# Transformer block: cross-attention, quantised convolutional feed-forward, second cross-attention, mixture of experts

A Trainium2 kernel in raw Bass, and a series of changes to it. Each change is traced through the code, then its result is given.

The kernel handles 64 sequences as 16 groups of four and overlaps five stages: in one period, stages n, a, b, d and c work on five successive groups. Within a period each compute engine takes its steps in the order of its own string in `TURNS`, while the SP program issues the loads of inputs, the copies of keys from `qkht` into `kbd` and the stores of results. Buffers are fixed SBUF and PSUM tensors, most of them single. Cumulative semaphores order the engines: `Signal.at(g, k)` gives the count `g * self.per + k` that a step of group g waits for. On the vector engine, dependent small operations are linked by `Chain`, which waits after each one.

## The inputs

The reference program's inputs, by name, type and shape:

~~~text
x: float32 [64, 128, 128]
ctx_1024: float32 [64, 120, 128]
L0_xattn_Wq: float32 [128, 128]
L0_xattn_bq: float32 [128]
L0_xattn_Wkv: float32 [128, 256]
L0_xattn_bkv: float32 [256]
L0_xattn_Wproj: float32 [128, 128]
L0_xattn_bproj: float32 [128]
L0_xattn_gq: float32 [8]
L0_xattn_gk: float32 [8]
L0_ffn_w1: float32 [512, 128]
L0_ffn_conv_w: float32 [512, 1, 3]
L0_ffn_conv_b: float32 [512]
L0_ffn_w2: float32 [128, 512]
L1_xattn_w1_w: float32 [128, 128]
L1_xattn_w1_b: float32 [128]
L1_xattn_w2_w: float32 [128, 256]
L1_xattn_w2_b: float32 [128]
L1_ffn_gate_w: float32 [128, 8]
L1_ffn_Wg: float32 [8, 128, 256]
L1_ffn_Wu: float32 [8, 128, 256]
L1_ffn_Wd: float32 [8, 256, 128]
~~~

## The kernel

This version passes the check below. Parts that the changes do not touch are left out, as marked.

~~~python
from contextlib import ExitStack
import concourse.bass as bass
from concourse import mybir
F32 = mybir.dt.float32
F16 = mybir.dt.float16
BF16 = mybir.dt.bfloat16
I32 = mybir.dt.int32
ALU = mybir.AluOpType
ACT = mybir.ActivationFunctionType
AX = mybir.AxisListType
B, S, SC, D = 64, 128, 120, 128
GB = 4
NG = B // GB
T = GB * S
H = 16
HD = D // H
HQ = 4
NQ = H // HQ
HID = 512
KB = HID // 128
E, I = 8, 256
SIDE = (2, 4, 6)
NU = E * I // 128
EPS_LN, EPS_RMS, CLIP = 1e-5, 1e-6, 1e-5
MAGIC = 12582912.0
RSQRT_SEED = 1597463007.0
WSCALE = 64.0
LINKS_N, LINKS_A, LINKS_B, LINKS_D = 11, 16, 31, 27
class Signal:
    def __init__(self, sem, per):
        self.sem, self.per = sem, per
    def at(self, g, k=1):
        return g * self.per + k
TURNS = {
    "pe": ("accbaaacccccbbccabcadbcbcbabbcdcacdacaccabcacabcadadaaacacbaacccbaabcbcaaadcaacbdacaacbaca"
           "ccabaadcaacbccacbnaabcccacbccbaadcababcadad"),
    "act": ("accbccaccbabcaacaccabbdcccbdbacccadacacacbcaacaabdaacacabacdbccacababadabaccdbabcadaaccacb"
            "baaccaacaanccabcabacccbaccbccabaacbdaaddcab"),
    "dve": ("abccacbccacccbabadcbcbabcccaaccdabacccbaabaccdaccadacaabadacaccbabaccacaaababaccdbaaacbcac"
            "candabadcccaabcacbaabaacabccdcbacacbcbacdad"),
    "pool": ("cdbbbcacccbcbcabbdcbacccdcaccaabaabcaadcadacabadcacacaaaccaaaacbbbcccaabaaaaccaaaacdbbbcbc"
             "ndcabacbacccdaaadaccbacabaacccaabcaccccacdb"),
}
def build_program(nc, x, ctx, ctx_t, wq, bq, wkv, bkv, wproj, bproj, gq, gk, w1t, conv_w, conv_b,
                  w2t, aw1t, aw1b, aw2t, aw2b, gate, wg, wu, wd, ident, out):
    stack = ExitStack()
    with stack:
        def sb(name, shape, dt=F32):
            return stack.enter_context(nc.sbuf_tensor(name, shape, dt))
        def signal(name, per=1):
            return Signal(stack.enter_context(nc.semaphore(name)), per)
# ... lines 52 to 56 left out
        wmean = sb("wmean", [128, 2])
        winv = sb("winv", [128, 2])
        cw_s, cb_s = sb("cw_s", [128, KB, 3]), sb("cb_s", [128, KB])
        aw1_s, aw1b_s, aw2_s = sb("aw1_s", [128, D]), sb("aw1b_s", [128, 1]), sb("aw2_s", [128, 2, D])
        gate_f = sb("gate_f", [128, E])
        gate_h, gate_l = sb("gate_h", [128, E], F16), sb("gate_l", [128, E], F16)
        wg_h, wg_l, wu_h, wu_l = (sb(n, [128, E * I], F16) for n in ("wg_h", "wg_l", "wu_h", "wu_l"))
        wd_s = sb("wd_s", [128, NU, D])
        id_f, id_h = sb("id_f", [128, 128]), sb("id_h", [128, 128], F16)
        ones = sb("ones", [128, 128])
        magic, unmagic = sb("magic", [128, 1]), sb("unmagic", [128, 1])
        xin, xres, xres_b = (sb(n, [128, GB, D]) for n in ("xin", "xres", "xres_b"))
        ctxt_a = sb("ctxt_a", [128, GB, SC])
        xn1, xn1t = sb("xn1", [128, GB, D]), sb("xn1t", [128, T])
        qb, kb = sb("qb", [128, GB, D]), sb("kb", [128, GB, D])
        qsq, ksq = sb("qsq", [128, GB, D]), sb("ksq", [128, GB, D])
        ms, rr = sb("ms", [128, 2, GB * H]), sb("rr", [128, 2, GB * H])
        root = sb("root", [128, 2, GB * H])
        nt = sb("nt", [128, 2, GB * H])
        q_st = sb("q_st", [128, GB, H, 32], F16)
        k_st = sb("k_st", [128, GB, H, 32], F16)
        q_hi, k_hi = sb("q_hi", [128, GB, D], F16), sb("k_hi", [128, GB, D], F16)
        v_st = sb("v_st", [128, GB, H, HD + 1])
        qkht = sb("qkht", [128, GB * (S + SC)], F16)
        kbd = sb("kbd", [128, GB, H, SC], F16)
        st_t = sb("st_t", [128, NQ * (S + SC)], F16)
        probs = sb("probs", [128, HQ, NQ, S])
        w1_f, w2_f = probs[:, 0, :, :].rearrange("p n s -> p (n s)"), probs[:, 1, :, :]
        o_t = sb("o_t", [128, HQ * S])
        rden = sb("rden", [128, HQ, NQ])
        o_n, on_t = sb("o_n", [128, GB, D]), sb("on_t", [128, T])
        x1 = sb("x1", [128, GB, D])
        stats = sb("stats", [128, 3, GB, 6])
        mv = sb("mv", [128, 3, GB, 2])
        lnd, lnr, lnt, lnv, lnm = (sb(n, [128, 3, GB]) for n in ("lnd", "lnr", "lnt", "lnv", "lnm"))
# ... lines 92 to 108 left out
        xn3t, bft = sb("xn3t", [128, T]), sb("bft", [128, T])
        nmax1 = sb("nmax1", [128, GB])
        p1, p1n = sb("p1", [128, GB, SC]), sb("p1n", [128, GB, SC])
        l1, rl1 = sb("l1", [128, GB]), sb("rl1", [128, GB])
        p1t, oct_ = sb("p1t", [128, T]), sb("oct_", [128, T])
        x3 = sb("x3", [128, GB, D])
        gmax, gsum = sb("gmax", [128, GB]), sb("gsum", [128, GB])
        gsub, gexp = sb("gsub", [128, GB, E]), sb("gexp", [128, GB, E])
        x4h, x4l = sb("x4h", [128, T], F16), sb("x4l", [128, T], F16)
        aff = sb("aff", [128, 2, GB, E])
        tg = sb("tg", [128, 2, T])
        gw, us, hu = (sb(n, [128, 3, T]) for n in ("gw", "us", "hu"))
        acc, acc2 = sb("acc", [128, GB, D]), sb("acc2", [128, GB, D])
        side = sb("side", [128, 2, GB, D])
        pa = stack.enter_context(nc.psum_tensor("pa", [128, 4, 512], F32))
        pb = stack.enter_context(nc.psum_tensor("pb", [128, 512], F32))
        pg = stack.enter_context(nc.psum_tensor("pg", [128, 512], F32))
        pu = stack.enter_context(nc.psum_tensor("pu", [128, 512], F32))
        py = stack.enter_context(nc.psum_tensor("py", [128, GB, D], F32))
        BM, BO = 2, 3
# ... lines 129 to 192 left out
        block = stack.enter_context(nc.Block())
        def later(g):
            return not (isinstance(g, int) and g == 0)
        def periods(eng, body):
            body(0, None, None, None, None)
            body(1, 0, None, None, None)
            body(2, 1, 0, None, None)
            body(3, 2, 1, 0, None)
            body(4, 3, 2, 1, 0)
            for i in range(5, NG):
                body(i, i - 1, i - 2, i - 3, i - 4)
            body(None, NG - 1, NG - 2, NG - 3, NG - 4)
            body(None, None, NG - 1, NG - 2, NG - 3)
            body(None, None, None, NG - 1, NG - 2)
            body(None, None, None, None, NG - 1)
        a_steps = ["xn1t", "qkv", "rms", "rms_k", "rms_q", "qkht"] + [("max", 0, c) for c in range(4)]
        a_steps.append(("stacks", 0))
        for t in range(GB):
            steps = [("scores", t, 0), ("max", t + 1, 0), ("scores", t, 1), ("values", t, 0), ("max", t + 1, 1),
# ... lines 212 to 225 left out
        def run_turns(engine, n, a, b, d, c, do_a, do_b, do_c):
            groups = {"n": n, "a": a, "b": b, "d": d, "c": c}
            do = {"n": do_a, "a": do_a, "b": do_b, "d": do_b, "c": do_c}
            steps = {stage: iter(stage_steps[stage]) for stage in groups}
            for stage in TURNS[engine]:
                step = next(steps[stage])
                if groups[stage] is not None:
                    do[stage](step, groups[stage])
        def split_head(ap):
            return ap.rearrange("p t (h d) -> p t h d", h=H)
        def nth(e):
            return sum(1 for other in range(e + 1) if (other in SIDE) == (e in SIDE))
        def named(step):
            return (step, 0, 0) if isinstance(step, str) else (*step, 0)[:3]
# ... lines 240 to 244 left out
        def _(sp):
            row = lambda v: v.partition_broadcast(128)
            small = [(wq_s[:, :], wq), (wk_s[:, :], wkv[:, 0:D]), (wv_s[:, :], wkv[:, D:2 * D]), (wp_s[:, :], wproj),
# ... lines 248 to 251 left out
                     (id_f[:, :], ident), (wd_s[:, :, :], wd)]
            sp.dma_start(xin[:, :, :], x_g[0]).then_inc(xin_in.sem, 16)
            sp.dma_start(ctxt_a[:, :, :], ctxt_g[0]).then_inc(ctxa_in.sem, 16)
            for dst, src in small:
                sp.dma_start(dst, src).then_inc(small_in.sem, 16)
            sp.dma_start(w_stage, wg).then_inc(wg_in.sem, 16)
            sp.dma_start(xres[:, :, :], x_g[0]).then_inc(xres_in.sem, 16)
            sp.dma_start(ctxt_b[:, :, :], ctxt_g[0]).then_inc(ctxb_in.sem, 16)
            sp.dma_start(ctxn_b[0:SC, :, :], ctx_g[0]).then_inc(ctxb_in.sem, 16)
            sp.wait_ge(wg_used.sem, 1)
            sp.dma_start(w_stage, wu).then_inc(wu_in.sem, 16)
            def body(n, a, b, d, c):
                if a is not None and not (isinstance(a, int) and a == NG - 1):
                    sp.wait_ge(v_ps.sem, v_ps.at(a))
                    sp.dma_start(ctxt_a[:, :, :], ctxt_g[a + 1]).then_inc(ctxa_in.sem, 16)
                    sp.wait_ge(xres_b_done.sem, xres_b_done.at(a))
                    sp.dma_start(xres[:, :, :], x_g[a + 1]).then_inc(xres_in.sem, 16)
                if a is not None:
                    sp.wait_ge(qkht_done.sem, qkht_done.at(a))
                    for h in range(H):
                        rows = slice(h * HD, (h + 1) * HD)
                        sp.dma_start(kbd[rows, :, h, :],
                                     qkht[rows, GB * S:GB * (S + SC)].rearrange("p (t k) -> p t k", t=GB))\
                          .then_inc(kbd_in[h // HQ].sem, 16)
                if d is not None and not (isinstance(d, int) and d == NG - 1):
                    sp.wait_ge(oc_ps.sem, oc_ps.at(d))
                    sp.dma_start(ctxt_b[:, :, :], ctxt_g[d + 1]).then_inc(ctxb_in.sem, 16)
                    sp.dma_start(ctxn_b[0:SC, :, :], ctx_g[d + 1]).then_inc(ctxb_in.sem, 16)
                if n is not None and not (isinstance(n, int) and n == NG - 1):
                    sp.wait_ge(xn1_done.sem, xn1_done.at(n))
                    sp.dma_start(xin[:, :, :], x_g[n + 1]).then_inc(xin_in.sem, 16)
                if c is not None:
                    sp.wait_ge(sum_done.sem, sum_done.at(c, len(SIDE)))
                    sp.dma_start(out_g[c], acc2[:, :, :]).then_inc(out_done.sem, 16)
            body(0, None, None, None, None)
            body(1, 0, None, None, None)
            body(2, 1, 0, None, None)
            body(3, 2, 1, 0, None)
            body(4, 3, 2, 1, 0)
            for i in range(5, NG - 1):
                body(i, i - 1, i - 2, i - 3, i - 4)
            body(NG - 1, NG - 2, NG - 3, NG - 4, NG - 5)
            body(None, NG - 1, NG - 2, NG - 3, NG - 4)
            body(None, None, NG - 1, NG - 2, NG - 3)
            body(None, None, None, NG - 1, NG - 2)
            body(None, None, None, None, NG - 1)
            sp.wait_ge(out_done.sem, out_done.at(NG - 1, 16))
        @block.tensor
        def _(pe):
# ... lines 301 to 303 left out
            def do_a(step, g):
                name, t, c = named(step)
                if name == "xn1t":
                    pe.wait_ge(xn1_done.sem, xn1_done.at(g))
                    for j in range(GB):
                        mm = pe.transpose(pa[:, 0, j * S:(j + 1) * S], xn1[:, j, :], id_f[:, :])
                    mm.then_inc(xn1t_ps.sem, 1)
                elif name == "qkv":
                    pe.wait_ge(xn1t_done.sem, xn1t_done.at(g))
# ... lines 313 to 495 left out
            def do_c(part, g):
                what, u = part
                us = slice(u * 128, (u + 1) * 128)
                if what in "gu":
                    if what == "g":
                        if u == 0:
                            pe.wait_ge(x4l_done.sem, x4l_done.at(g))
                            if later(g):
                                pe.wait_ge(gw_done.sem, gw_done.at(g - 1, NU))
                        else:
                            pe.wait_ge(gw_done.sem, gw_done.at(g, u))
                        o, w_hi, w_lo, done = pg, wg_h, wg_l, g_ps
                    else:
                        if u == 0:
                            if later(g):
                                pe.wait_ge(us_done.sem, us_done.at(g - 1, NU))
                        else:
                            pe.wait_ge(us_done.sem, us_done.at(g, u))
                        o, w_hi, w_lo, done = pu, wu_h, wu_l, u_ps
                    pe.matmul(o[:, :], w_hi[:, us], x4h[:, :], start=True, stop=False)
                    pe.matmul(o[:, :], w_hi[:, us], x4l[:, :], start=False, stop=False)
                    pe.matmul(o[:, :], w_lo[:, us], x4h[:, :], start=False, stop=True).then_inc(done.sem, 1)
                else:
                    e, half = divmod(u, 2)
                    if half == 0:
                        if e == 0:
                            if later(g):
                                pe.wait_ge(comb_done.sem, comb_done.at(g - 1, nth(E - 1)))
                        elif e - 1 in SIDE:
                            pe.wait_ge(side_done.sem, side_done.at(g, nth(e - 1)))
                        else:
                            pe.wait_ge(comb_done.sem, comb_done.at(g, nth(e - 1)))
                    pe.wait_ge(hu_done.sem, hu_done.at(g, u + 1))
                    for j in range(GB):
                        mm = pe.matmul(py[:, j, :], hu[:, u % 3, j * S:(j + 1) * S], wd_s[:, u, :],
                                       start=(half == 0 and j == 0), stop=(half == 1), skip_group_check=True)
                    if half:
                        mm.then_inc(d_ps.sem, 1)
            def body(n, a, b, d, c):
                if pb_last:
                    step, _ = pb_last.pop()
                    pb_last.append((step, c if step in d_steps else d))
                run_turns("pe", n, a, b, d, c, do_a, do_b, do_c)
            periods(pe, body)
        @block.scalar
        def _(act):
            act.wait_ge(small_in.sem, 16 * 21)
            act.activation(gate_h[:, :], gate_f[:, :], ACT.Copy, scale=WSCALE)
            act.wait_ge(wg_in.sem, 16)
            act.activation(wg_h[:, :], w_stage, ACT.Copy, scale=WSCALE).then_inc(wg_hi.sem, 1)
            act.wait_ge(wu_in.sem, 16)
            act.activation(wu_h[:, :], w_stage, ACT.Copy, scale=WSCALE).then_inc(wg_hi.sem, 1)
            act.wait_ge(pad_done.sem, 1)
            def normalise(n, src, dst):
                for j in range(GB):
                    ins = act.activation(dst[:, j, :], src[:, j, :], ACT.Identity, bias=lnm[:, n, j:j + 1],
                                         scale=lnr[:, n, j:j + 1])
                return ins
            def do_a(step, g):
                name, t, c = named(step)
                if name == "ln1":
                    act.wait_ge(ln1_ready.sem, ln1_ready.at(g))
                    if later(g):
                        act.wait_ge(xn1t_ps.sem, xn1t_ps.at(g - 1))
                    normalise(0, xin, xn1).then_inc(xn1_done.sem, 1)
                elif name == "xn1t":
                    act.wait_ge(xn1t_ps.sem, xn1t_ps.at(g))
                    act.activation(xn1t[:, :], pa[:, 0, :], ACT.Copy).then_inc(xn1t_done.sem, 1)
                elif name == "qkv":
                    act.wait_ge(qb_done.sem, qb_done.at(g))
                    act.activation(qsq[:, :, :], qb[:, :, :], ACT.Square).then_inc(qk_sq.sem, 1)
                    act.wait_ge(kb_done.sem, kb_done.at(g))
                    act.activation(ksq[0:SC, :, :], kb[0:SC, :, :], ACT.Square).then_inc(qk_sq.sem, 1)
                elif name == "rms_k":
                    act.wait_ge(kf_done.sem, kf_done.at(g))
                    act.activation(k_hi[0:SC, :, :], kb[0:SC, :, :], ACT.Copy).then_inc(kh_done.sem, 1)
                elif name == "rms_q":
                    act.wait_ge(q_hi_done.sem, q_hi_done.at(g))
                    act.activation(q_st[:, :, :, 0:HD], q_hi[:, :, :].rearrange("p t (h d) -> p t h d", h=H),
                                   ACT.Copy).then_inc(first_done.sem, 1)
                    act.wait_ge(kh_done.sem, kh_done.at(g))
                    act.activation(k_st[0:SC, :, :, 0:HD], k_hi[0:SC, :, :].rearrange("p t (h d) -> p t h d", h=H),
                                   ACT.Copy).then_inc(first_done.sem, 1)
                elif name == "qkht":
                    act.wait_ge(qkht_ps.sem, qkht_ps.at(g))
                    act.activation(qkht[:, :], pa16[:, 0:GB * (S + SC)], ACT.Copy).then_inc(qkht_done.sem, 1)
                elif name == "stacks":
                    act.wait_ge(st_ps.sem, st_ps.at(g, t + 1))
                    act.activation(st_t[:, :], pm16[:, 0:NQ * (S + SC)], ACT.Copy).then_inc(st_done.sem, 1)
                elif name == "scores":
                    act.wait_ge(s_ps.sem, s_ps.at(g, 2 * t + c + 1))
                    for i in (2 * c, 2 * c + 1):
                        act.activation(probs[0:SC, i, :, :], pa[0:SC, i % 2, :], ACT.Exp).then_inc(p_done.sem, 1)
                elif name == "values" and c == 1:
                    act.wait_ge(o_ps.sem, o_ps.at(g, t + 1))
                    act.activation(o_t[:, :], pa[:, BO, :], ACT.Copy).then_inc(o_done.sem, 1)
                elif name == "ont":
                    act.wait_ge(ont_ps.sem, ont_ps.at(g))
                    act.activation(on_t[:, :], pa[:, BM, :], ACT.Copy).then_inc(ont_done.sem, 1)
            def do_b(step, g):
                name, t, c = named(step)
# ... lines 597 to 605 left out
                elif name == "quant":
                    act.wait_ge(sc1_done.sem, sc1_done.at(g))
                    for j in range(GB):
                        ins = act.activation(xr[:, j, :], xn2[:, j, :], ACT.Identity, bias=magic[:, 0:1],
                                             scale=sc1[:, j:j + 1])
                    ins.then_inc(xr_done.sem, 1)
                    for j in range(GB):
                        ins = act.activation(dg[:, j, :], id_f[:, :], ACT.Copy, scale=inv1[:, j:j + 1])
                    ins.then_inc(dg_done.sem, 1)
                elif name == "xit":
                    act.wait_ge(xit_ps.sem, xit_ps.at(g))
                    act.activation(xi_t[:, :], pb[:, :], ACT.Identity, bias=unmagic[:, 0:1]).then_inc(xit_done.sem, 1)
                elif name == "sbc":
                    act.wait_ge(sbc_ps.sem, sbc_ps.at(g))
                    act.activation(sbc[:, :, :], pb[:, :], ACT.Copy).then_inc(sbc_done.sem, 1)
                elif name == "fc1":
                    act.wait_ge(hs_done.sem, hs_done.at(g, t + 1))
                    act.activation(cv[:, t % 2, :, :], hs[:, t % 2, :, 1:S + 1], ACT.Identity,
                                   bias=cb_s[:, t:t + 1], scale=cw_s[:, t, 1:2]).then_inc(mid_done.sem, 1)
                elif name == "taps":
                    act.wait_ge(cv_done.sem, cv_done.at(g, t + 1))
                    act.activation(th[:, t % 2, :], cv2[:, t % 2, :, :], ACT.Tanh, scale=0.5).then_inc(th_done.sem, 1)
                elif name == "h2t":
                    act.wait_ge(sc2_done.sem, sc2_done.at(g, t + 1))
                    act.activation(hr[:, t % 2, :], pb[:, :], ACT.Identity, bias=magic[:, 0:1],
                                   scale=sc2[:, t:t + 1]).then_inc(hr_done.sem, 1)
                elif name == "hit":
                    act.wait_ge(hit_ps.sem, hit_ps.at(g, t + 1))
                    act.activation(hi_t[:, t, :, :], pb[:, :], ACT.Identity, bias=unmagic[:, 0:1])\
                       .then_inc(hit_done.sem, 1)
                elif name == "xn3t":
                    act.wait_ge(xn3t_ps.sem, xn3t_ps.at(g))
                    act.activation(xn3t[:, :], pb[:, :], ACT.Copy).then_inc(xn3t_done.sem, 1)
                elif name == "bf":
                    act.wait_ge(bf_ps.sem, bf_ps.at(g))
                    act.activation(bft[:, :], pb[:, :], ACT.Identity, bias=aw1b_s[:, 0:1]).then_inc(bf_done.sem, 1)
                elif name == "s1":
                    act.wait_ge(nmax1_done.sem, nmax1_done.at(g))
                    for j in range(GB):
                        ins = act.activation(p1[:, j, :], pb[:, j * SC:(j + 1) * SC], ACT.Exp, bias=nmax1[:, j:j + 1],
                                             scale=D ** -0.5, accum_out=l1[:, j:j + 1])
                    ins.then_inc(p1_done.sem, 1)
                elif name == "p1t":
                    act.wait_ge(p1t_ps.sem, p1t_ps.at(g))
                    act.activation(p1t[0:SC, :], pb[0:SC, :], ACT.Copy).then_inc(p1t_done.sem, 1)
                elif name == "oc":
                    act.wait_ge(oc_ps.sem, oc_ps.at(g))
                    act.activation(oct_[:, :], pb[:, :], ACT.Copy).then_inc(oc_done.sem, 1)
                elif name == "xn4t":
                    act.wait_ge(xn4t_ps.sem, xn4t_ps.at(g))
                    if later(g):
                        act.wait_ge(u_ps.sem, u_ps.at(g - 1, NU))
                    act.activation(x4h[:, :], pb[:, :], ACT.Copy).then_inc(x4h_done.sem, 1)
                elif name == "gate":
                    act.wait_ge(gsub_done.sem, gsub_done.at(g))
                    act.activation(gexp[:, :, :], gsub[:, :, :], ACT.Exp, scale=1.0 / WSCALE).then_inc(gexp_done.sem, 1)
            def do_c(part, g):
                what, u = part
                if what == "g":
                    act.wait_ge(g_ps.sem, g_ps.at(g, u + 1))
                    act.activation(tg[:, u % 2, :], pg[:, :], ACT.Tanh, scale=0.5 / WSCALE).then_inc(tg_done.sem, 1)
                if what == "d" and u % 2 and u // 2 in SIDE:
                    e = u // 2
                    act.wait_ge(d_ps.sem, d_ps.at(g, e + 1))
                    if e == SIDE[0]:
                        act.wait_ge(aff_done.sem, aff_done.at(g))
                    if nth(e) == 3:
                        act.wait_ge(sum_done.sem, sum_done.at(g, 1))
                    for j in range(GB):
                        ins = act.activation(side[:, nth(e) % 2, j, :], py[:, j, :], ACT.Copy, scale=aff[:, g % 2, j, e:e + 1])
                    ins.then_inc(side_done.sem, 1)
                if what == "u":
                    act.wait_ge(u_ps.sem, u_ps.at(g, u + 1))
                    act.activation(us[:, u % 3, :], pu[:, :], ACT.Copy, scale=0.5 / WSCALE ** 2).then_inc(us_done.sem, 1)
            periods(act, lambda n, a, b, d, c: run_turns("act", n, a, b, d, c, do_a, do_b, do_c))
        @block.gpsimd
        def _(pool):
            for tile, value in ((ones[:, :], 1.0), (magic[:, :], MAGIC), (unmagic[:, :], -MAGIC), (q_st[:, :, :, :], 0.0),
                                (ms[:, :, :], 0.0), (k_st[:, :, :, :], 0.0), (v_st[:, :, :, :], 1.0),
                                (kbd[:, :, :, :], 0.0), (hs[:, :, :, :], 0.0)):
                ins = pool.memset(tile, value)
            ins.then_inc(pad_done.sem, 1)
            pool.wait_ge(pad_done.sem, 1)
            pool.memset(k_st[:, :, :, 3 * HD:3 * HD + 1], 1.0)
            pool.wait_ge(setup_done.sem, 1)
            def do_a(step, g):
                name, t, c = named(step)
                if name == "xn1t":
                    pool.wait_ge(xres_in.sem, xres_in.at(g, 16))
                    if later(g):
                        pool.wait_ge(x1_done.sem, x1_done.at(g - 1))
                    pool.tensor_tensor(xres_b[:, :, :], xres[:, :, :], bp_s[:, :].unsqueeze(1).broadcast_to([128, GB, D]),
                                       ALU.add).then_inc(xres_b_done.sem, 1)
                elif name == "rms_q":
                    pool.wait_ge(q_hi_done.sem, q_hi_done.at(g))
                    one = ones[:, :].rearrange("p (h d) -> p h d", h=H).unsqueeze(1).broadcast_to([128, GB, H, HD])
                    pool.tensor_tensor(q_st[:, :, :, 2 * HD:3 * HD], split_head(q_hi[:, :, :]), one, ALU.mult).then_inc(dup_done.sem, 1)
                    pool.wait_ge(kh_done.sem, kh_done.at(g))
                    pool.tensor_tensor(k_st[0:SC, :, :, HD:2 * HD], split_head(k_hi[0:SC, :, :]), one[0:SC], ALU.mult).then_inc(dup_done.sem, 1)
            def do_c(part, g):
                what, u = part
                if what == "u":
                    pool.wait_ge(gw_done.sem, gw_done.at(g, u + 1))
                    pool.wait_ge(us_done.sem, us_done.at(g, u + 1))
                    pool.tensor_tensor(hu[:, u % 3, :], gw[:, u % 3, :], us[:, u % 3, :], ALU.mult)\
                        .then_inc(hu_done.sem, 1)
                elif what == "d" and u % 2 and nth(u // 2) > 1 and u // 2 in SIDE:
                    n = nth(u // 2)
                    if n == 2 and later(g):
                        pool.wait_ge(out_done.sem, out_done.at(g - 1, 16))
                    pool.wait_ge(side_done.sem, side_done.at(g, n))
                    if n == 3:
                        pool.wait_ge(sum_done.sem, sum_done.at(g, 1))
                    pool.tensor_tensor(acc2[:, :, :], side[:, 1, :, :] if n == 2 else acc2[:, :, :],
                                       side[:, n % 2, :, :], ALU.add).then_inc(sum_done.sem, 1)
                elif what == "d" and u == NU - 1:
                    pool.wait_ge(sum_done.sem, sum_done.at(g, 2))
                    pool.wait_ge(comb_done.sem, comb_done.at(g, nth(E - 1)))
                    pool.tensor_tensor(acc2[:, :, :], acc2[:, :, :], acc[:, :, :], ALU.add).then_inc(sum_done.sem, 1)
            def do_b(step, g):
                name, t, c = named(step)
                if name == "fc2":
                    pool.wait_ge(x2_done.sem, x2_done.at(g))
                    pool.tensor_tensor(x2b[:, :, :], x2[:, :, :], a2b_s[:, :].unsqueeze(1).broadcast_to([128, GB, D]),
                                       ALU.add).then_inc(x2b_done.sem, 1)
            periods(pool, lambda n, a, b, d, c: run_turns("pool", n, a, b, d, c, do_a, do_b, do_c))
        @block.vector
        def _(dve):
            class Chain:
                def __init__(self, sig):
                    self.sig, self.g, self.k = sig, 0, 0
                def start(self, g):
                    self.g, self.k = g, 0
                def link(self, ins):
                    self.k += 1
                    ins.then_inc(self.sig.sem, 1)
                    dve.wait_ge(self.sig.sem, self.sig.at(self.g, self.k))
                def end(self):
                    if self.k != self.sig.per:
                        raise ValueError(f"{self.k} links")
            cn, ca, cb, cd, cs = Chain(link_n), Chain(link_a), Chain(link_b), Chain(link_d), Chain(link_s)
            def rsqrt(chain, y, v, root, r):
                chain.link(dve.tensor_scalar(y.bitcast(I32), v.bitcast(I32), -0.5, RSQRT_SEED, ALU.mult, ALU.add))
                chain.link(dve.tensor_tensor(root, v, y, ALU.mult))
                for last in (False, False, True):
                    chain.link(dve.scalar_tensor_tensor(out=r, in0=root, scalar=-0.5, in1=y, op0=ALU.mult, op1=ALU.mult))
                    if not last:
                        dve.scalar_tensor_tensor(out=root, in0=r, scalar=1.5, in1=root, op0=ALU.add, op1=ALU.mult)
                    ins = dve.scalar_tensor_tensor(out=y, in0=r, scalar=1.5, in1=y, op0=ALU.add, op1=ALU.mult)
                    if not last:
                        chain.link(ins)
                return ins
            def layernorm(chain, n, src):
                for j in range(GB):
                    ins = dve.bn_stats(stats[:, n, j, :], src[:, j, :])
                chain.link(ins)
                dve.tensor_copy(lnv[:, n, 0:1], stats[:, n, 0, 1:2])
                for j in range(GB):
                    ins = dve.bn_aggr(mv[:, n, j, :], stats[:, n, j, :])
                chain.link(ins)
                chain.link(dve.tensor_scalar(lnv[:, n, :], mv[:, n, :, 1], EPS_LN, None, ALU.add))
                chain.link(rsqrt(chain, lnr[:, n, :], lnv[:, n, :], lnd[:, n, :], lnt[:, n, :]))
                return dve.scalar_tensor_tensor(out=lnm[:, n, :], in0=mv[:, n, :, 0], scalar=-1.0, in1=lnr[:, n, :],
                                                op0=ALU.mult, op1=ALU.mult)
# ... lines 770 to 861 left out
            def do_b(step, g):
# ... lines 863 to 900 left out
                elif name == "fc2":
# ... lines 902 to 906 left out
                    for j in range(GB):
                        ins = dve.scalar_tensor_tensor(out=x2[:, j, :], in0=pb[:, j * D:(j + 1) * D],
                                                       scalar=inv2[:, j:j + 1], in1=x1[:, j, :],
                                                       op0=ALU.mult, op1=ALU.add)
                    ins.then_inc(x2_done.sem, 1)
                elif name == "ln3":
                    dve.wait_ge(x2_done.sem, x2_done.at(g))
# ... lines 914 to 918 left out
                    dve.tensor_scalar(nmax1[:, :], nmax1[:, :], D ** -0.5, None, ALU.mult).then_inc(nmax1_done.sem, 1)
                elif name == "p1n":
                    dve.wait_ge(p1_done.sem, p1_done.at(g))
                    cd.link(dve.reciprocal(rl1[:, :], l1[:, :]))
                    dve.tensor_tensor(p1n[:, :, :], p1[:, :, :], rl1[:, :].unsqueeze(2).broadcast_to([128, GB, SC]),
                                      ALU.mult).then_inc(p1n_done.sem, 1)
                elif name == "fused":
                    dve.wait_ge(fu_ps.sem, fu_ps.at(g))
                    dve.wait_ge(x2b_done.sem, x2b_done.at(g))
                    if later(g):
                        dve.wait_ge(comb_done.sem, comb_done.at(g - 1, 1))
                    dve.tensor_tensor(x3[:, :, :], pb[:, :].rearrange("p (t d) -> p t d", t=GB), x2b[:, :, :],
                                      ALU.add).then_inc(x3_done.sem, 1)
                elif name == "ln4":
                    dve.wait_ge(x3_done.sem, x3_done.at(g))
                    layernorm(cd, 2, x3).then_inc(ln_ready.sem, 1)
                elif name == "xn4t":
                    dve.wait_ge(xn4t_ps.sem, xn4t_ps.at(g))
                    dve.wait_ge(x4h_done.sem, x4h_done.at(g))
                    dve.tensor_tensor(x4l[:, :], pb[:, :], x4h[:, :], ALU.subtract).then_inc(x4l_done.sem, 1)
                elif name == "gate":
                    dve.wait_ge(lg_ps.sem, lg_ps.at(g))
                    lg = pb[:, 0:GB * E].rearrange("p (t e) -> p t e", t=GB)
                    cd.link(dve.tensor_reduce(gmax[:, :], lg, AX.X, ALU.max))
                    dve.tensor_tensor(gsub[:, :, :], lg, gmax[:, :].unsqueeze(2).broadcast_to([128, GB, E]),
                                      ALU.subtract).then_inc(gsub_done.sem, 1)
                    dve.wait_ge(gexp_done.sem, gexp_done.at(g))
                    cd.link(dve.tensor_reduce(gsum[:, :], gexp[:, :, :], AX.X, ALU.add))
                    cd.link(dve.reciprocal(gsum[:, :], gsum[:, :]))
                    dve.tensor_tensor(aff[:, g % 2, :, :], gexp[:, :, :], gsum[:, :].unsqueeze(2).broadcast_to([128, GB, E]),
                                      ALU.mult).then_inc(aff_done.sem, 1)
            def do_c(part, g):
                what, u = part
                if what == "u":
                    dve.wait_ge(tg_done.sem, tg_done.at(g, u + 1))
                    dve.scalar_tensor_tensor(out=gw[:, u % 3, :], in0=tg[:, u % 2, :], scalar=1.0, in1=pg[:, :],
                                             op0=ALU.add, op1=ALU.mult).then_inc(gw_done.sem, 1)
                elif what == "d" and u % 2 and u // 2 not in SIDE:
                    e = u // 2
                    dve.wait_ge(d_ps.sem, d_ps.at(g, e + 1))
                    if e:
                        dve.wait_ge(comb_done.sem, comb_done.at(g, nth(e) - 1))
                    else:
                        dve.wait_ge(aff_done.sem, aff_done.at(g))
                        if later(g):
                            dve.wait_ge(sum_done.sem, sum_done.at(g - 1, len(SIDE)))
                    before = acc if e else x3
                    for j in range(GB):
                        ins = dve.scalar_tensor_tensor(out=acc[:, j, :], in0=py[:, j, :], scalar=aff[:, g % 2, j, e:e + 1],
                                                       in1=before[:, j, :], op0=ALU.mult, op1=ALU.add)
                    ins.then_inc(comb_done.sem, 1)
            def body(n, a, b, d, c):
                for chain, g in ((cn, n), (ca, a), (cb, b), (cd, d)):
                    if g is not None:
                        chain.start(g)
                run_turns("dve", n, a, b, d, c, do_a, do_b, do_c)
                for chain, g in ((cn, n), (ca, a), (cb, b), (cd, d)):
                    if g is not None:
                        chain.end()
            periods(dve, body)
def kernel(x, ctx_1024, L0_xattn_Wq, L0_xattn_bq, L0_xattn_Wkv, L0_xattn_bkv, L0_xattn_Wproj, L0_xattn_bproj,
# ... lines 980 to 984 left out
    def a(v):
        return np.asarray(v)
# ... lines 987 to 1004 left out
    args = [nc.dram_tensor(n, v.shape, mybir.dt.from_np(v.dtype), kind="ExternalInput").ap() for n, v in arrays.items()]
    result = nc.dram_tensor("out_x", (B, S, D), F32, kind="ExternalOutput").ap()
# ... lines 1007 to 1010 left out
~~~

## The check

Each version is built for the chip and then run in the instruction-level simulator with its race detector on. The run must end, and the outputs must be finite and agree with the reference within bounds. A version can fail by a data race (a PSUM bank conflict among them), a semaphore race, a deadlock, NaN or inf, wrong values, a read of memory that it has not written, or a refusal by the build. The simulator fills memory that was never written with NaN and refuses most reads of bytes that still belong to an earlier tile.

## Change 1, to the kernel above

This one passes the check and is taken as given; some later changes start from it.

~~~diff
--- before.py
+++ after.py
@@ -32,14 +32,14 @@
     def at(self, g, k=1):
         return g * self.per + k
 TURNS = {
-    "pe": ("accbaaacccccbbccabcadbcbcbabbcdcacdacaccabcacabcadadaaacacbaacccbaabcbcaaadcaacbdacaacbaca"
-           "ccabaadcaacbccacbnaabcccacbccbaadcababcadad"),
-    "act": ("accbccaccbabcaacaccabbdcccbdbacccadacacacbcaacaabdaacacabacdbccacababadabaccdbabcadaaccacb"
-            "baaccaacaanccabcabacccbaccbccabaacbdaaddcab"),
-    "dve": ("abccacbccacccbabadcbcbabcccaaccdabacccbaabaccdaccadacaabadacaccbabaccacaaababaccdbaaacbcac"
-            "candabadcccaabcacbaabaacabccdcbacacbcbacdad"),
-    "pool": ("cdbbbcacccbcbcabbdcbacccdcaccaabaabcaadcadacabadcacacaaaccaaaacbbbcccaabaaaaccaaaacdbbbcbc"
-             "ndcabacbacccdaaadaccbacabaacccaabcaccccacdb"),
+    "pe": ("bcacccacabcacbacbccccdacbaadbacbacaccaadaabcbaabccccddbcccacccacccbcccbaabdnbaadbaaaaacbac"
+            "acbacbcaacaaaacadcababcadbcabaacabcabaadccd"),
+    "act": ("ccaccbacccbbacbcaacacccddcbaaacaabaacbcadababacbcbcccacccdccbccccaacccdabdbaaabadaabaccbaa"
+            "bcaacaabcacaacbcaaabacbcaaababadcbdacdccnda"),
+    "dve": ("cccabcabbccccacaaacdcbccabacaaacbbacaacdbdbcbcabacacbccdcccaccccccacdbcaabaabaacabaabcaaba"
+            "adnacdacabcabcaaccdaabadcbccbabaaaabacdaccd"),
+    "pool": ("cbcabbdcdcbcccabcabbadccaacbadbcaaadacbbacaaaabcaacacadbbabccaacbbdcabacbacccadcccacbccadb"
+            "cnccbacabbccaacaccccadaacacacaaaaadacacaabc"),
 }
 def build_program(nc, x, ctx, ctx_t, wq, bq, wkv, bkv, wproj, bproj, gq, gk, w1t, conv_w, conv_b,
                   w2t, aw1t, aw1b, aw2t, aw2b, gate, wg, wu, wd, ident, out):
@@ -115,7 +115,7 @@
         gmax, gsum = sb("gmax", [128, GB]), sb("gsum", [128, GB])
         gsub, gexp = sb("gsub", [128, GB, E]), sb("gexp", [128, GB, E])
         x4h, x4l = sb("x4h", [128, T], F16), sb("x4l", [128, T], F16)
-        aff = sb("aff", [128, 2, GB, E])
+        aff = sb("aff", [128, GB, E])
         tg = sb("tg", [128, 2, T])
         gw, us, hu = (sb(n, [128, 3, T]) for n in ("gw", "us", "hu"))
         acc, acc2 = sb("acc", [128, GB, D]), sb("acc2", [128, GB, D])
@@ -555,8 +555,6 @@
                 name, t, c = named(step)
                 if name == "ln1":
                     act.wait_ge(ln1_ready.sem, ln1_ready.at(g))
-                    if later(g):
-                        act.wait_ge(xn1t_ps.sem, xn1t_ps.at(g - 1))
                     normalise(0, xin, xn1).then_inc(xn1_done.sem, 1)
                 elif name == "xn1t":
                     act.wait_ge(xn1t_ps.sem, xn1t_ps.at(g))
@@ -653,8 +651,6 @@
                     act.activation(oct_[:, :], pb[:, :], ACT.Copy).then_inc(oc_done.sem, 1)
                 elif name == "xn4t":
                     act.wait_ge(xn4t_ps.sem, xn4t_ps.at(g))
-                    if later(g):
-                        act.wait_ge(u_ps.sem, u_ps.at(g - 1, NU))
                     act.activation(x4h[:, :], pb[:, :], ACT.Copy).then_inc(x4h_done.sem, 1)
                 elif name == "gate":
                     act.wait_ge(gsub_done.sem, gsub_done.at(g))
@@ -672,7 +668,7 @@
                     if nth(e) == 3:
                         act.wait_ge(sum_done.sem, sum_done.at(g, 1))
                     for j in range(GB):
-                        ins = act.activation(side[:, nth(e) % 2, j, :], py[:, j, :], ACT.Copy, scale=aff[:, g % 2, j, e:e + 1])
+                        ins = act.activation(side[:, nth(e) % 2, j, :], py[:, j, :], ACT.Copy, scale=aff[:, j, e:e + 1])
                     ins.then_inc(side_done.sem, 1)
                 if what == "u":
                     act.wait_ge(u_ps.sem, u_ps.at(g, u + 1))
@@ -925,8 +921,6 @@
                 elif name == "fused":
                     dve.wait_ge(fu_ps.sem, fu_ps.at(g))
                     dve.wait_ge(x2b_done.sem, x2b_done.at(g))
-                    if later(g):
-                        dve.wait_ge(comb_done.sem, comb_done.at(g - 1, 1))
                     dve.tensor_tensor(x3[:, :, :], pb[:, :].rearrange("p (t d) -> p t d", t=GB), x2b[:, :, :],
                                       ALU.add).then_inc(x3_done.sem, 1)
                 elif name == "ln4":
@@ -945,7 +939,7 @@
                     dve.wait_ge(gexp_done.sem, gexp_done.at(g))
                     cd.link(dve.tensor_reduce(gsum[:, :], gexp[:, :, :], AX.X, ALU.add))
                     cd.link(dve.reciprocal(gsum[:, :], gsum[:, :]))
-                    dve.tensor_tensor(aff[:, g % 2, :, :], gexp[:, :, :], gsum[:, :].unsqueeze(2).broadcast_to([128, GB, E]),
+                    dve.tensor_tensor(aff[:, :, :], gexp[:, :, :], gsum[:, :].unsqueeze(2).broadcast_to([128, GB, E]),
                                       ALU.mult).then_inc(aff_done.sem, 1)
             def do_c(part, g):
                 what, u = part
@@ -964,7 +958,7 @@
                             dve.wait_ge(sum_done.sem, sum_done.at(g - 1, len(SIDE)))
                     before = acc if e else x3
                     for j in range(GB):
-                        ins = dve.scalar_tensor_tensor(out=acc[:, j, :], in0=py[:, j, :], scalar=aff[:, g % 2, j, e:e + 1],
+                        ins = dve.scalar_tensor_tensor(out=acc[:, j, :], in0=py[:, j, :], scalar=aff[:, j, e:e + 1],
                                                        in1=before[:, j, :], op0=ALU.mult, op1=ALU.add)
                     ins.then_inc(comb_done.sem, 1)
             def body(n, a, b, d, c):
~~~

## Change 2, on top of change 1

~~~diff
--- before.py
+++ after.py
@@ -199,7 +199,7 @@
             body(2, 1, 0, None, None)
             body(3, 2, 1, 0, None)
             body(4, 3, 2, 1, 0)
-            for i in range(5, NG):
+            with eng.Fori(5, NG) as i:
                 body(i, i - 1, i - 2, i - 3, i - 4)
             body(None, NG - 1, NG - 2, NG - 3, NG - 4)
             body(None, None, NG - 1, NG - 2, NG - 3)
@@ -261,6 +261,9 @@
             sp.wait_ge(wg_used.sem, 1)
             sp.dma_start(w_stage, wu).then_inc(wu_in.sem, 16)
             def body(n, a, b, d, c):
+                if n is not None and not (isinstance(n, int) and n == NG - 1):
+                    sp.wait_ge(xn1_done.sem, xn1_done.at(n))
+                    sp.dma_start(xin[:, :, :], x_g[n + 1]).then_inc(xin_in.sem, 16)
                 if a is not None and not (isinstance(a, int) and a == NG - 1):
                     sp.wait_ge(v_ps.sem, v_ps.at(a))
                     sp.dma_start(ctxt_a[:, :, :], ctxt_g[a + 1]).then_inc(ctxa_in.sem, 16)
@@ -288,7 +291,7 @@
             body(2, 1, 0, None, None)
             body(3, 2, 1, 0, None)
             body(4, 3, 2, 1, 0)
-            for i in range(5, NG - 1):
+            with sp.Fori(5, NG - 1) as i:
                 body(i, i - 1, i - 2, i - 3, i - 4)
             body(NG - 1, NG - 2, NG - 3, NG - 4, NG - 5)
             body(None, NG - 1, NG - 2, NG - 3, NG - 4)
~~~

The change turns the steady-state loops of periods and of the SP program into Fori loops, and adds an xin load at the head of the SP body beside the existing one. Two things are to be checked: whether xin_in and xin match what the readers of each group wait for, and whether xn1_done.at(n) can be reached before SP issues that body's kbd transfers.

SP's opening load of `x_g[0]` brings `xin_in` to 16. In `body(0, None, None, None, None)` the new block waits for `xn1_done.at(0)`, which is 1, and issues the load of `x_g[1]`. The `a` and `d` blocks are skipped, because both are None. The older block then waits for the same `xn1_done.at(0)`, already met, and issues the same load into `xin` again.

SP does not wait on `xin_in` between these two writes. The Trainium skill's page "DMA: Bandwidth & Descriptors" states that one queue does not order the writes of two DMAs; only the completion semaphore does. The second write of `xin` therefore races with the first. The bytes agree, but `xin_in` then reaches 48, three groups' worth, with two groups loaded.

For the second place, `body(1, 0, None, None, None)` asks at its head for `xn1_done` 2, above the `kbd` transfers. ACT's string puts `n` after all but one of its `a` turns, some of which need group 0's keys. That fault lies one body later, so the race in `body(0)` is met first.

Verdict: it fails with a data race.

Result: the version failed with a data race.

~~~text
RaceCondition: Single-core race (core 0)
WRITE(xin) without proper synchronization with prior op WRITE(xin) that updates xin_in to 32, but this WRITE only waited on xin_in >= 16. Both are SDMA packets (numbered per (queue, engine) ring, over the whole run, in the order their producers registered them): prior is packets on HWDGE queue of SP (qSPDynamicHW) engines 0,1,2,3,4,5,6,7,8,9,10,11,12,13,14,15 (#28 on engine 0); current is packets on HWDGE queue of SP (qSPDynamicHW) engines 0,1,2,3,4,5,6,7,8,9,10,11,12,13,14,15 (#29 on engine 0): same ring (engine 0), but no packet from #28 up to (not including) #29 carries DMB or WB, and a bit [cut]
[cut]
~~~

## Change 3, on top of change 1

~~~diff
--- before.py
+++ after.py
@@ -199,7 +199,7 @@
             body(2, 1, 0, None, None)
             body(3, 2, 1, 0, None)
             body(4, 3, 2, 1, 0)
-            for i in range(5, NG):
+            with eng.Fori(5, NG) as i:
                 body(i, i - 1, i - 2, i - 3, i - 4)
             body(None, NG - 1, NG - 2, NG - 3, NG - 4)
             body(None, None, NG - 1, NG - 2, NG - 3)
~~~

The change turns the steady-state loop in periods, which the four compute engines share, into a Fori loop, while SP's own loop stays unrolled. Two things are to be checked: whether the group held in pb_last is right on every iteration of a body traced once, and whether the wait values and later(g) choices made with a runtime i equal those of the unrolled periods.

At the head of each PE body, `pb_last.append((step, c if step in d_steps else d))` renames the held group. The previous body's d group is the present c, and its b group is the present d. At i = 5 the earlier `body(4, 3, 2, 1, 0)` had d = 1 and b = 2, which are i - 4 and i - 3. Between trips, (i - 1) - 3 is i - 4 and (i - 1) - 2 is i - 3. After i = 15 the held groups are 12 and 13, the c and d of `body(None, NG - 1, NG - 2, NG - 3, NG - 4)`. `body(4, 3, 2, 1, 0)` takes the same full string as a trip, so the step held at entry is the same too.

`Signal.at` is `g * self.per + k`, linear in i, so the 11 trips wait for the unrolled counts. `later(g)` is false only for the integer 0; the smallest group in the loop is 5 - 4 = 1, so true is right throughout. `aff[:, j, e:e + 1]` has no group index. `Chain.start` resets `k`, and `run_turns` builds fresh iterators for each body.

Verdict: it passes the check.

Result: the version passed the check.

## Change 4, on top of change 1

~~~diff
--- before.py
+++ after.py
@@ -288,7 +288,7 @@
             body(2, 1, 0, None, None)
             body(3, 2, 1, 0, None)
             body(4, 3, 2, 1, 0)
-            for i in range(5, NG - 1):
+            with sp.Fori(5, NG - 1) as i:
                 body(i, i - 1, i - 2, i - 3, i - 4)
             body(NG - 1, NG - 2, NG - 3, NG - 4, NG - 5)
             body(None, NG - 1, NG - 2, NG - 3, NG - 4)
~~~

The change turns the steady-state loop of the SP program into a Fori loop from 5 to NG - 1, while periods stays unrolled. Two things are to be checked: whether x_g, ctxt_g, ctx_g and out_g are addressed at the right group when indexed with a runtime i, and whether the guards on NG - 1 and the wait values select what each unrolled iteration selected.

The loop takes i = 5 to 14, ten trips. Its DRAM operands are `x_g[n + 1]`, `x_g[a + 1]` and `ctxt_g[a + 1]`, `ctxt_g[d + 1]` and `ctx_g[d + 1]`, and `out_g[c]`. They resolve to groups i + 1, i, i - 2 and i - 4, so they cover 6 to 15, 5 to 14, 3 to 12 and 1 to 10. `body(4, 3, 2, 1, 0)` ends at 5, 4, 2 and 0, and the body after the loop goes on with 15, 13 and 11 for the last three, so no group is skipped or repeated. The SBUF operands carry no group index, and the 16 `kbd` transfers use only `h`.

Each guard is `not (isinstance(n, int) and n == NG - 1)`, or the same with `a` or `d`. For a runtime value it is true. The unrolled trips had n at most 14, a at most 13 and d at most 11, never 15, so they issued the loads too. The bodies in which n, a or d is 15 stand after the loop with Python integers. Waits such as `xn1_done.at(n)` and `sum_done.at(c, len(SIDE))` are linear in i and give the unrolled counts.

Verdict: it passes the check.

Result: the version passed the check.

## Change 5, on top of change 4

~~~diff
--- before.py
+++ after.py
@@ -199,7 +199,7 @@
             body(2, 1, 0, None, None)
             body(3, 2, 1, 0, None)
             body(4, 3, 2, 1, 0)
-            for i in range(5, NG):
+            with eng.Fori(5, NG) as i:
                 body(i, i - 1, i - 2, i - 3, i - 4)
             body(None, NG - 1, NG - 2, NG - 3, NG - 4)
             body(None, None, NG - 1, NG - 2, NG - 3)
@@ -261,6 +261,9 @@
             sp.wait_ge(wg_used.sem, 1)
             sp.dma_start(w_stage, wu).then_inc(wu_in.sem, 16)
             def body(n, a, b, d, c):
+                if n is not None and not (isinstance(n, int) and n == NG - 1):
+                    sp.wait_ge(xn1_done.sem, xn1_done.at(n))
+                    sp.dma_start(xin[:, :, :], x_g[n + 1]).then_inc(xin_in.sem, 16)
                 if a is not None and not (isinstance(a, int) and a == NG - 1):
                     sp.wait_ge(v_ps.sem, v_ps.at(a))
                     sp.dma_start(ctxt_a[:, :, :], ctxt_g[a + 1]).then_inc(ctxa_in.sem, 16)
@@ -277,9 +280,6 @@
                     sp.wait_ge(oc_ps.sem, oc_ps.at(d))
                     sp.dma_start(ctxt_b[:, :, :], ctxt_g[d + 1]).then_inc(ctxb_in.sem, 16)
                     sp.dma_start(ctxn_b[0:SC, :, :], ctx_g[d + 1]).then_inc(ctxb_in.sem, 16)
-                if n is not None and not (isinstance(n, int) and n == NG - 1):
-                    sp.wait_ge(xn1_done.sem, xn1_done.at(n))
-                    sp.dma_start(xin[:, :, :], x_g[n + 1]).then_inc(xin_in.sem, 16)
                 if c is not None:
                     sp.wait_ge(sum_done.sem, sum_done.at(c, len(SIDE)))
                     sp.dma_start(out_g[c], acc2[:, :, :]).then_inc(out_done.sem, 16)
~~~

The change turns the loop in periods into a Fori loop and moves the xin load, with its wait on xn1_done, from near the end of the SP body to its head. Two things are to be checked: whether the group held in pb_last is right on every iteration of the loop, and whether xn1_done.at(n) can be reached before SP issues that body's kbd transfers.

The head of the PE body renames the group in `pb_last` with `c if step in d_steps else d`. The previous body's d and b groups are i - 4 and i - 3, the present c and d, at loop entry and between trips alike. This place holds.

ACT raises `xn1_done` once per group, at its `n` turn. `body(0, None, None, None, None)` needs 1 and passes. `body(1, 0, None, None, None)` now begins by waiting for `xn1_done.at(1)`, which is 2, above every other line of that body. ACT's string ends in `nda`, so all but one of its `a` turns for group 0 come before group 1's `ln1`. Among them is `stacks`, which waits for `st_ps` to reach 1.

PE takes the `a_steps` in order, four `max` steps before `stacks`. The `max` products take group 0's keys from `kbd`, filled by 16 transfers, four on each `kbd_in` semaphore: 4 × 16 = 64 counts. SP issues them below its head wait. So SP waits for ACT, ACT for PE, and PE for `kbd_in[0]` from SP. The circle closes in `body(1, 0, None, None, None)`, before any loop starts.

Verdict: it deadlocks.

Result: the version deadlocked.

~~~text
DeadlockException: Deadlock detected!
simulate(): machine quiescent with 29 timeline(s) still parked — deadlock:
  core 0 I-341: parked on SemWait { wait: SyncWait { sync_type: semaphore, id: 133, ant_name: Some("kbd0_in"), wait_mode: sem_ge_imm, wait_value: Some(64), wait_reg: None }, receive_overhead_ns: 12 }
  core 0 I-4348: parked on SemWait { wait: SyncWait { sync_type: semaphore, id: 139, ant_name: Some("st_ps"), wait_mode: sem_ge_imm, wait_value: Some(1), wait_reg: None }, receive_overhead_ns: 8 }
  core 0 I-4350: parked on DeviceAcquire { device: Engine { engine: Activation, component: WAIT_STAGE }, role: OTHER, parts: DeviceParts { mask: 65535, mode: 0 } }
  core 0 I-4351: parked on DeviceAcquire { device: Engine { engine: Activation, component: WAIT_STAGE }, role: OTHER, parts: DeviceParts { mask: 65535, mode: 0 } }
[cut]
~~~
